# A change to a kernel

A Trainium2 kernel in raw Bass. Each change is traced through the code before it is run; then its result is given, and at the end why.

## The inputs

The reference program's inputs, by name, type and shape:

~~~text
x: float32 [32, 128, 128]
fside_Bx1x1024x16_0: float32 [32, 1, 128, 16]
cond_1024: float32 [32, 128]
L0_cond_W: float32 [128, 128]
L0_cond_fc_bias: float32 [128]
L0_attn_c: float32 [16, 64, 8]
L0_attn_Wq: float32 [128, 128]
L0_attn_bq: float32 [128]
L0_attn_Wk: float32 [128, 128]
L0_attn_bk: float32 [128]
L0_attn_Wv: float32 [128, 128]
L0_attn_bv: float32 [128]
L0_attn_Wo: float32 [128, 128]
L0_attn_bo: float32 [128]
L0_attn_rel_table: float32 [127, 16]
L0_cond2_W: float32 [128, 256]
L0_cond2_b: float32 [128]
L0_cond2_alpha: float32 [128]
L0_ffn_Wg: float32 [8, 128]
L0_ffn_ln_scale: float32 [8, 128]
L0_ffn_ln_bias: float32 [8, 128]
L0_ffn_W1: float32 [8, 128, 32]
L0_ffn_b1: float32 [8, 32]
L0_ffn_W2: float32 [8, 32, 128]
L0_ffn_b2: float32 [8, 128]
L1_cond_Wx: float32 [128, 512]
L1_cond_Wh: float32 [128, 512]
L1_cond_b: float32 [512]
L1_attn_omega: float32 [64, 64]
L1_attn_wq: float32 [1024, 128]
L1_attn_wk: float32 [1024, 128]
L1_attn_wv: float32 [1024, 128]
L1_attn_wo: float32 [128, 1024]
L1_attn_bo: float32 [128]
L1_cond2_Wx: float32 [128, 512]
L1_cond2_Wh: float32 [128, 512]
L1_cond2_b: float32 [512]
L1_ffn_Wr: float32 [128, 16]
L1_ffn_br: float32 [16]
L1_ffn_W1: float32 [16, 128, 128]
L1_ffn_b1: float32 [16, 128]
L1_ffn_g1: float32 [16, 128]
L1_ffn_be1: float32 [16, 128]
L1_ffn_W2: float32 [16, 128, 128]
L1_ffn_b2: float32 [16, 128]
L2_cond_Wx: float32 [128, 512]
L2_cond_Wh: float32 [128, 512]
L2_cond_b: float32 [512]
L2_attn_W_q: float32 [128, 128]
L2_attn_W_dkv: float32 [128, 32]
L2_attn_W_uk: float32 [32, 128]
L2_attn_W_uv: float32 [32, 128]
L2_attn_W_o: float32 [128, 128]
L2_attn_ln_gamma: float32 [32]
L2_attn_ln_beta: float32 [32]
L2_cond2_W_z: float32 [128, 128]
L2_cond2_U_z: float32 [128, 128]
L2_cond2_C_z: float32 [128, 128]
L2_cond2_b_z: float32 [128]
L2_cond2_W_r: float32 [128, 128]
L2_cond2_U_r: float32 [128, 128]
L2_cond2_C_r: float32 [128, 128]
L2_cond2_b_r: float32 [128]
L2_cond2_W: float32 [128, 128]
L2_cond2_U: float32 [128, 128]
L2_cond2_C: float32 [128, 128]
L2_cond2_b: float32 [128]
L2_ffn_ew: float32 [6, 3]
L2_ffn_act_w: float32 [6]
L2_ffn_We: float32 [20, 128, 128]
L2_ffn_be: float32 [20, 128]
L2_ffn_Wq: float32 [6, 128, 128]
L2_ffn_Wk: float32 [6, 128, 128]
L2_ffn_Wv: float32 [6, 128, 128]
L2_ffn_Wo: float32 [6, 128, 128]
L2_ffn_ln_g: float32 [128]
L2_ffn_ln_b: float32 [128]
L3_cond_weight: float32 [128, 128]
L3_attn_Wq: float32 [128, 128]
L3_attn_Wk: float32 [128, 128]
L3_attn_Wv: float32 [128, 128]
L3_attn_Wo: float32 [128, 128]
L3_cond2_router_W: float32 [256, 8]
L3_cond2_router_bias: float32 [8]
L3_cond2_w1: float32 [128, 256]
L3_cond2_w3: float32 [128, 256]
L3_cond2_w2: float32 [256, 128]
L3_cond2_W1e: float32 [8, 128, 128]
L3_cond2_W2e: float32 [8, 128, 128]
L3_ffn_Wp: float32 [128, 128]
L3_ffn_sim_matrix: float32 [8, 128]
L3_ffn_temperature: float32 []
L3_ffn_W1: float32 [8, 128, 512]
L3_ffn_b1: float32 [8, 512]
L3_ffn_W2: float32 [8, 512, 128]
L3_ffn_b2: float32 [8, 128]
~~~

## The kernel

This version passes the check below. Parts that the changes do not touch are left out, as marked.

~~~python
import math
from contextlib import ExitStack, contextmanager
import numpy as np
import concourse.bass as bass
from concourse import mybir
F32 = mybir.dt.float32
ALU = mybir.AluOpType
ACT = mybir.ActivationFunctionType
AX_X = mybir.AxisListType.X
P = 128
NB = 32
NTOK = NB * P
# ... lines 13 to 50 left out
class Core:
    def __init__(self, nc, ctx):
# ... lines 53 to 57 left out
        self.gates = ctx.enter_context(nc.sbuf_tensor("gates", [P, NB * 16], F32))
# ... lines 59 to 63 left out
        self.const = View(self.ctile, "const")
# ... lines 65 to 70 left out
    before = nc.snapshot_sems()
# ... lines 72 to 82 left out
def past(eng, sem, value):
    if not isinstance(value, int) or value > 0:
        eng.wait_ge(sem, value)
def tok(t, n):
    return bass.ds(t, n)
def low_rank_stage(core, dram, rel):
    nc, w, ps = core.nc, core.pack(0), core.ps
    with stage_scope(nc) as ctx:
        sb = lambda name, shape: ctx.enter_context(nc.sbuf_tensor("lr_" + name, shape, F32))
# ... lines 92 to 104 left out
            sp.dma_start(core.ctile[:, :], dram["const"]).then_inc(core.loaded["const"], 16)
# ... lines 106 to 108 left out
        def _(pool):
            pool.memset(core.fill[:, :], 0.0).then_inc(core.filled, 1)
            pool.wait_ge(core.loaded["f"], 16)
            def copy(b, p, first):
                if not first:
                    pool.wait_ge(gram_done, b - 1)
                pool.tensor_copy(factor[:, p, :], core.b[0:16, tok(b * P, P)]).then_inc(factor_ready, 1)
# ... lines 116 to 140 left out
        def _(dve):
# ... lines 142 to 150 left out
            def split_bias(h):
# ... lines 152 to 154 left out
                first, second = left[:, 0, :].unsqueeze(1), left[:, 1, :].unsqueeze(1)
# ... lines 156 to 158 left out
                dve.tensor_tensor(first, whole, parts[0], ALU.subtract).then_inc(split, 1)
                dve.wait_ge(split, done + 2)
                dve.tensor_copy(parts[1], first).then_inc(split, 1)
                dve.wait_ge(split, done + 3)
                dve.tensor_tensor(second, first, parts[1], ALU.subtract).then_inc(split, 1)
# ... lines 164 to 173 left out
        def _(act):
            act.wait_ge(shift_ready, 1)
            with act.Fori(0, NB // 2) as i:
                for p in range(2):
                    b = i * 2 + p
                    act.wait_ge(y_done, b + 1)
                    act.activation(core.a[:, tok(b * P, P)], ps[:, 2 + p, 0:P], ACT.Gelu,
                                   bias=shift[:, tok(b, 1)]).then_inc(gelu_done, 1)
def attention_stage(core, name, steps, unroll, heads, cfg, next_load=None):
    nc, ps, const = core.nc, core.ps, core.const
# ... lines 184 to 194 left out
    with stage_scope(nc) as ctx:
        sb = lambda n, shape: ctx.enter_context(nc.sbuf_tensor(f"{name}_{n}", shape, F32))
# ... lines 197 to 203 left out
        parts, tm, ident16 = [ctx.enter_context(nc.sbuf_tensor(f"{name}_{n}", [P, P], B16))
# ... lines 205 to 249 left out
        def _(pool):
# ... lines 251 to 253 left out
            pool.tensor_copy(pick[:, :, :], const("top_pick").unsqueeze(2).broadcast_to([P, 4, P])).then_inc(
# ... lines 255 to 261 left out
            def split_max(st):
                n = st.n
                tops, rest, none = [tile[:, :].rearrange("p (g t) -> p g t", g=4) for tile in (mt, left, nothing)]
                part = [parts[:, :].rearrange("p (g c) -> p g c", g=4)[:, :, 4 * k:4 * k + 4] for k in range(3)]
# ... lines 266 to 269 left out
                pool.tensor_tensor(part[0], tops, none, ALU.add).then_inc(s["split"], 1)
                pool.wait_ge(s["split"], n * 3 + 1)
                pool.tensor_tensor(rest, tops, part[0], ALU.subtract).then_inc(s["split"], 1)
                pool.wait_ge(s["split"], n * 3 + 2)
                pool.tensor_tensor(part[1], rest, none, ALU.add).then_inc(s["split"], 1)
                pool.wait_ge(s["split"], n * 3 + 3)
                pool.tensor_tensor(part[2], rest, part[1], ALU.subtract).then_inc(s["parts_ready"], 1)
# ... lines 277 to 493 left out
        def _(dve):
# ... lines 495 to 504 left out
            def normalise(st):
# ... lines 506 to 514 left out
                if not two:
                    dve.tensor_tensor(o[:, :].rearrange("p (h g d) -> p h g d", g=2, d=dh), by_tile(turned, 0, dh),
                                      scale.broadcast_to([P, 8, 2, dh]), ALU.mult).then_inc(s["context_ready"], 1)
                else:
                    tiles = turned.rearrange("p (g b r c) -> p g b r c", g=4, b=2, r=2)[:, :, :, :, 0:dh]
                    over = rs[:, :].rearrange("p (g b r) -> p g b r", g=4, b=2).unsqueeze(4)
                    dve.tensor_tensor(o[:, :].rearrange("p (b g r d) -> p g b r d", b=2, g=4, r=2), tiles,
                                      over.broadcast_to([P, 4, 2, 2, dh]), ALU.mult).then_inc(s["context_ready"], 1)
# ... lines 523 to 536 left out
def plain_attention(core, k, rel=None):
    w, const, ps = core.pack(k), core.const, core.ps
    with_bias = rel is not None
    def cfg(nc, ctx, s, name, qt, km, ot):
# ... lines 541 to 553 left out
        def pool(pool, st):
            n, m = st.n, st.m
            past(pool, s["v_done"], n - 1)
            pool.tensor_copy(src[:, m % 2, :], core.a[:, tok(n * P, P)]).then_inc(s["source_ready"], 1)
# ... lines 558 to 573 left out
        def dve_k(dve, st, bank, head_mask):
            n, m = st.n, st.m
            dve.wait_ge(s["qk_done"], n + 1)
            dve.scalar_tensor_tensor(out=km[:, m % 2, :, :], in0=ps[:, bank, P:2 * P].unsqueeze(1).broadcast_to([P, 4, P]),
                                     scalar=bk, in1=head_mask.unsqueeze(2).broadcast_to([P, 4, P]),
                                     op0=ALU.add, op1=ALU.mult).then_inc(s["k_ready"], 1)
        def dve_out(dve, st, bank):
            n, m = st.n, st.m
            xb = core.x[:, tok(n * P, P)]
# ... lines 583 to 586 left out
        if with_bias:
            def bias_turned(pe, out, g):
                for part in range(3):
                    pe.matmul(out, ident16[:, :], rel[:, part, g * BANK:(g + 1) * BANK].rearrange(
                        "p (t j) -> p t j", t=4), start=(part == 0), stop=False, skip_group_check=True)
# ... lines 592 to 601 left out
AHEAD = 4
# ... lines 603 to 618 left out
def in_group(bank, k, gates=1):
    return bank[:, 0:gates * AHEAD * NB].rearrange("p (g t b) -> p g t b", g=gates, t=AHEAD)[:, :, k % AHEAD, :]
# ... lines 621 to 624 left out
class Wave:
    def __init__(self, i, c):
        self.i, self.c = i, c
    def s(self, offset=0):
        return self.i * WAVE_PERIOD + (self.c + offset)
    def every4(self, lag):
# ... lines 631 to 637 stand in the diff
    with eng.Fori(0, (last - first) // WAVE_PERIOD) as i:
        for c in range(first, first + WAVE_PERIOD):
            body(Wave(i, c), False)
    for c in range(last, end):
        body(Wave(0, c), True)
FIRST_LAG, FIRST_KNOWN = 16, 28
def leaky_experts_lstm_stage(core, next_load):
    nc, ps, const = core.nc, core.ps, core.const
    w, v = core.pack(1), core.pack(2)
    NE, NH = 8, 256
    ALL, TURN, OUT = 4, 5, 6
    HIDDEN, ROUTED, UNITS, TURNED, OUTPUT = 4, 5, 7, 9, 10
    NEWTON = 12
    I32, B16 = mybir.dt.int32, mybir.dt.bfloat16
    FILLS = (2, 3, 2, 3)
    with stage_scope(nc) as ctx:
        sb = lambda n, shape, t=F32: ctx.enter_context(nc.sbuf_tensor(f"first_{n}", shape, t))
        sem = lambda n: nc.alloc_semaphore("first_" + n)
        ring = sb("leaky_states", [P, WAVE_PERIOD, NB])
        leak, half_b = sb("leak_twice", [P, 1]), sb("half_bias", [P, 1])
        gl, gz, pre_act = (sb(n, [P, 1, NB]) for n in ("leaky_tanh", "gz", "pre_act"))
        rhs = sb("router_centre_hidden", [P, NE + P + NH])
# ... lines 660 to 662 left out
        lg, hot, g = sb("scores", [P, NE]), sb("hot", [P, NE]), sb("gate", [P, P])
        best, first = sb("best", [P, 1]), sb("first", [P, 1])
        sq = sb("square", [P, P + 1])
        var, half_var, inv, part = (sb(n, [P, 1]) for n in ("variance", "half_variance", "inverse", "part"))
# ... lines 667 to 675 left out
        pick = sb("gate_pick", [96, 4, AHEAD, NB], B16)
        s = {n: sem(n) for n in [
# ... lines 678 to 680 left out
            "hot_ready", "unit_ready", "masked_ready", "turn_done", "gelu_ready", "gt_ready", "out_done", "stored",
            "z_done", "th_ready", "parts", "c_ready", "gate_ready", "tc_ready", "h_ready", "const_ready"]}
        block = ctx.enter_context(nc.Block())
        def tile_at(st, lag, known):
            if (st.c - lag) % 4 or known and not 0 <= (st.c - lag) // 4 < NB:
                return None
            return st.every4(lag)
# ... lines 688 to 691 left out
        def run(eng, body):
            wave_loop(eng, body, FIRST_KNOWN, P - AHEAD, P + FIRST_LAG)
        def ring_tile(st, lag):
            m = (st.c - lag) // 4 % 4
            return ring[:, 4 * m:4 * m + 4, :].rearrange("p t b -> p (t b)")
        def leaky_state(st):
            return const("cond").unsqueeze(1) if st.c == 0 else ring[:, (st.c - 1) % WAVE_PERIOD, :].unsqueeze(1)
# ... lines 699 to 702 left out
        def _(pool):
# ... lines 704 to 706 left out
            def newton(tile):
                at = tile * NEWTON
# ... lines 709 to 711 left out
                for r in range(3):
                    pool.tensor_tensor(part[:, :], inv[:, :], inv[:, :], ALU.mult).then_inc(s["newton"], 1)
                    pool.wait_ge(s["newton"], at + (4 * r + 2))
                    pool.tensor_tensor(part[:, :], part[:, :], half_var[:, :], ALU.mult).then_inc(s["newton"], 1)
                    pool.wait_ge(s["newton"], at + (4 * r + 3))
                    pool.tensor_tensor(part[:, :], part[:, :], newton_const[:, 1:2], ALU.add).then_inc(s["newton"], 1)
                    pool.wait_ge(s["newton"], at + (4 * r + 4))
                    last = pool.tensor_tensor(inv[:, :], inv[:, :], part[:, :], ALU.mult)
# ... lines 720 to 729 left out
        def _(pe):
            wait_pack(pe, core, 1)
            def leaky_pre(quad, base):
                lo = 2 + quad % 2
                pe.matmul(ps[:, lo, 0:AHEAD * NB].rearrange("p (t b) -> p t b", t=AHEAD), w("WzT"),
                          positions(core.x, base, AHEAD), start=True, stop=False, skip_group_check=True)
            def leaky(st):
                past(pe, s["leaky_ready"], st.s())
                lo = st.c % 4 * NB
                pe.matmul(ps[:, 2 + st.c // 4 % 2, lo:lo + NB].unsqueeze(1), w("WhT"), leaky_state(st), start=False,
                          stop=True, skip_group_check=True).then_inc(s["leaky_z_done"], 1)
            def lstm(st):
                past(pe, s["h_ready"], st.s(-FIRST_LAG))
                state = const("cond").unsqueeze(1) if st.c == FIRST_LAG else positions(core.a, st.s(-FIRST_LAG - 1))
# ... lines 744 to 748 left out
            def lstm_pre(st):
                k, bank = st.c % 4, (st.c // 4 + 1) % 2
                if k == 0:
                    pe.wait_ge(s["stored"], st.every4(FIRST_LAG - 4) + 1)
# ... lines 753 to 761 left out
            def hidden(st, tile):
# ... lines 763 to 767 left out
                pe.matmul(ps[:, ALL, 0:NE + P + NH], ring_tile(st, HIDDEN), rhs[:, :], start=True, stop=True).then_inc(
# ... lines 769 to 773 left out
                past(pe, s["gt_ready"], tile)
# ... lines 775 to 777 left out
            def output(tile):
                pe.wait_ge(s["gelu_ready"], tile + 1)
                pe.wait_ge(s["gt_ready"], tile + 1)
                past(pe, s["stored"], tile)
# ... lines 782 to 825 left out
        def _(act):
            act.wait_ge(s["leak_ready"], 2)
            def lstm_tanh(st):
                act.wait_ge(s["z_done"], st.s(1 - FIRST_LAG))
                act.activation(th[:, :, :], ps[:, st.c // 4 % 2, :].rearrange(
                    "p (g t b) -> p g t b", g=4, t=AHEAD)[:, :, st.c % 4, :], ACT.Tanh).then_inc(s["th_ready"], 1)
# ... lines 832 to 842 left out
            def square(tile):
# ... lines 844 to 846 left out
                act.activation(sq[:, 0:P], ps[:, ALL, NE:NE + P], ACT.Square, scale=P ** -0.5).then_inc(
                    s["square_ready"], 1)
                act.activation(lg[:, :], ps[:, ALL, 0:NE], ACT.Copy).then_inc(s["scores_ready"], 1)
            def gelu(tile):
# ... lines 851 to 853 left out
                act.activation(gt[:, :], ps[:, TURN, NH:NH + P], ACT.Copy).then_inc(s["gt_ready"], 1)
# ... lines 855 to 871 left out
        def _(dve):
# ... lines 873 to 883 left out
            def fold(st):
# ... lines 885 to 888 left out
                if st.c == 1:
                    dve.wait_ge(s["shifts_done"], 1)
                    dve.tensor_tensor(b1[:, :], ps[:, TURN, 0:2], w("b1"), ALU.add).then_inc(s["folded"], 1)
                    dve.tensor_copy(rhs[:, 0:NE], w("WgT")).then_inc(s["folded"], 1)
                    dve.tensor_copy(rhs[:, NE:NE + P], const("center")).then_inc(s["folded"], 1)
                if st.c == 2:
                    dve.wait_ge(s["folded"], 11)
                    dve.wait_ge(s["centred_done"], 1)
                    dve.tensor_copy(rhs[:, NE + P:], ps[:, ALL, 0:NH]).then_inc(s["folded"], 1)
# ... lines 898 to 903 left out
            def prepare(st):
                if st.c == 6:
                    for base in (0, 32, 64):
                        dve.tensor_copy(pick[base:base + 4, :, :, :], const("gate_pick", rows=4).rearrange(
                            "p (g b) -> p g b", g=4).unsqueeze(2).broadcast_to([4, 4, AHEAD, NB])).then_inc(
# ... lines 909 to 936 left out
            def state(st):
                dve.wait_ge(s["gate_ready"], st.s(1 - FIRST_LAG))
                dve.wait_ge(s["tc_ready"], st.s(1 - FIRST_LAG))
                dve.tensor_tensor(positions(core.a, st.s(-FIRST_LAG)), tc[:, :].unsqueeze(1), og[:, :].unsqueeze(1),
# ... lines 941 to 961 left out
            def route(tile):
                dve.wait_ge(s["scores_ready"], tile + 1)
                dve.tensor_reduce(best[:, :], lg[:, :], AX_X, ALU.max).then_inc(s["route"], 1)
                dve.wait_ge(s["route"], tile * 3 + 1)
                dve.scalar_tensor_tensor(out=hot[:, :], in0=lg[:, :], scalar=best[:, :], in1=const("tie8"),
                                         op0=ALU.is_equal, op1=ALU.mult).then_inc(s["route"], 1)
                dve.wait_ge(s["route"], tile * 3 + 2)
                dve.tensor_reduce(first[:, :], hot[:, :], AX_X, ALU.max).then_inc(s["route"], 1)
                dve.wait_ge(s["route"], tile * 3 + 3)
                past(dve, s["turn_done"], tile)
                dve.tensor_scalar(g[:, 0:NE], hot[:, :], first[:, :], None, ALU.is_equal).then_inc(s["hot_ready"], 1)
            def units(tile):
                dve.wait_ge(s["inv_ready"], tile + 1)
                past(dve, s["masked_ready"], tile)
                dve.scalar_tensor_tensor(out=u[:, :], in0=ps[:, ALL, NE + P:NE + P + NH], scalar=inv[:, :],
# ... lines 977 to 980 left out
                dve.tensor_tensor(um[:, :].rearrange("p (e h) -> p e h", e=NE),
                                  u[:, :].rearrange("p (e h) -> p e h", e=NE),
                                  g[:, 0:NE].unsqueeze(2).broadcast_to([P, NE, 32]), ALU.mult).then_inc(
                    s["masked_ready"], 1)
            def store(tile):
                dve.wait_ge(s["out_done"], tile + 1)
                xs = positions(core.x, tile * 4, AHEAD)
                dve.tensor_tensor(xs, ps[:, OUT, 0:P].rearrange("p (t b) -> p t b", t=AHEAD), xs, ALU.add).then_inc(
                    s["stored"], 1)
            def body(st, known):
# ... lines 991 to 1006 left out
                tile = tile_at(st, OUTPUT, known)
                if tile is not None:
                    store(tile)
                if known:
                    fold(st)
                    prepare(st)
            run(dve, body)
def lstm_experts_lstm_stage(core, dram):
    nc, ps, const = core.nc, core.ps, core.const
# ... lines 1016 to 1025 stand in the diff
    B16 = mybir.dt.bfloat16
    gates = core.gate(NE)
    with stage_scope(nc) as ctx:
        sb = lambda n, shape, t=F32: ctx.enter_context(nc.sbuf_tensor(f"wave_{n}", shape, t))
        sem = lambda n: nc.alloc_semaphore("wave_" + n)
        th = sb("gates_tanh", [P, 4, HALF])
        og, c2, fc, ic, tc = (sb(n, [P, HALF]) for n in ("output_gate", "c_twice", "fc", "ic", "tc"))
        hb = sb("state_by_batch", [P, P])
        ring = sb("states", [P, 2, WAVE_PERIOD, NB])
        xq = sb("inputs", [P, 2, 2, AHEAD * NB])
# ... lines 1036 to 1038 left out
        pick = sb("group_pick", [96, P], B16)
        w1 = sb("w1_centred", [P, NE * P])
        b1_parts = sb("b1_parts", [P, 3, NE])
        b1_left = sb("b1_left", [P, 2, NE])
        b1_half = sb("b1_half", [P, 3, NE], B16)
        b1_rows = sb("b1_rows", [P, NE * P], B16)
        ones = sb("ones", [P, P], B16)
# ... lines 1046 to 1053 stand in the diff
        newton_const = sb("newton_constants", [P, 2, 4])
        unit = sb("unit", [P, 1])
        u = sb("units", [P, 2, BANK])
        ht = sb("hidden_turned", [P, 2, BANK])
        acc = sb("acc", [P, 2, 4, P])
        two = sb("sum_of_two", [P, 2, P])
        total_in = sb("sum_of_four", [P, 2, P])
        gt = sb("gates_turned", [P, 2, P])
        s = {n: sem(n) for n in [
# ... lines 1063 to 1065 left out
            "logits_done", "lg_ready", "route", "dist_tanh", "gates_ready", "gt_done", "gt_ready",
            "h_done", "square_ready", "summed", "eps_ready", "const_ready", "shift_ready", "guess_ready", "newton",
            "inv_ready", "unit_ready", "turn_done", "gelu_ready", "y_done", "y_added", "two_ready", "sum_ready",
            "total_done", "stored"]}
        block = ctx.enter_context(nc.Block())
        def item(st, lag, known):
            if known and not 0 <= st.c - lag < 4 * NB:
                return None
            return st.s(-lag), st.every4(lag), (st.c - lag) % 4
# ... lines 1075 to 1084 stand in the diff
            return [j for j in range(2) if 0 <= st.c - WAVE_LAG * (1 - j) < P]
        def half_of(tile, name, half):
            return tile(name).rearrange("p (g f) -> p g f", g=4)[:, :, half * HALF:(half + 1) * HALF]
        def quad(st):
            m = st.c // 4 % 4
            return slice(4 * m, 4 * m + 4)
# ... lines 1091 to 1094 left out
        def _(pool):
# ... lines 1096 to 1099 left out
            unit_quad = unit[:, :].unsqueeze(2).broadcast_to([P, AHEAD, NB])
            def input_quad(j, time, parity):
                xs = positions(core.x, time, AHEAD)
                pool.tensor_tensor(xq[:, j, parity, :].rearrange("p (t b) -> p t b", t=AHEAD), xs,
                                   unit_quad, ALU.mult).then_inc(s["x_earlier" if j else "x_later"], 1)
            def inputs(st, known):
# ... lines 1106 to 1108 left out
                if not known or 0 <= st.c + 4 - WAVE_LAG < P:
                    pool.wait_ge(s["stored"], st.every4(WAVE_LAG - 4) + 1)
                    input_quad(0, st.s(4 - WAVE_LAG), (st.c // 4 + 1) % 2)
            def keep(time, m):
                states = ring[:, 0, 4 * m:4 * m + 4, :]
                pool.tensor_tensor(positions(core.a, time, AHEAD), states, unit_quad, ALU.mult).then_inc(s["kept"], 1)
            def source(st, tile):
                m = (st.c - HSRC) // 4 % 4
                pool.wait_ge(s["h_ready"], tile * 4 + 4)
                states = ring[:, 1, 4 * m:4 * m + 4, :]
                pool.tensor_tensor(src[:, m, :].rearrange("p (t b) -> p t b", t=AHEAD), states,
                                   unit_quad, ALU.mult).then_inc(s["source_ready"], 1)
            def tile_gates(tile, m, group):
                pool.wait_ge(s["gates_ready"], group + 1)
                past(pool, s["y_added"], tile * 4 - 4)
                past(pool, s["gt_done"], tile - 1)
                pool.tensor_copy(g[:, m, 0:NE].unsqueeze(1), gates[:, tok(tile, 1), :]).then_inc(s["g_ready"], 1)
            def newton(n, q):
                m, at = q % 2, n * NEWTON
                hv, y, z = half_var[:, m, :], inv[:, m, :], part[:, m, :]
# ... lines 1129 to 1150 left out
            def body(st, known):
                it = item(st, UNIT, known)
                if it is not None:
                    newton(it[0], it[2])
                it = item(st, SUM, known)
                if it is not None and it[2] == 3:
                    tile_sum(it[0], it[1], (st.c - SUM) // 4 % 2)
                if st.c % 4 == 0:
                    inputs(st, known)
                tile = tile_at(st, KEPT, known)
                if tile is not None:
                    pool.wait_ge(s["h_ready"], st.s(-3))
                    keep(st.s(-KEPT), (st.c // 4 - 1) % 4)
                tile = tile_at(st, HSRC, known)
                if tile is not None:
                    past(pool, s["h_done"], tile * 4 - 12)
# ... lines 1167 to 1177 stand in the diff
            def bias(st, known):
                early = known and st.c + 1 < WAVE_LAG
                if known and st.c + 1 in (0, WAVE_LAG):
                    pe.wait_ge(s["halved"], 3 if early else 6)
                    pe.wait_ge(s["bias_ready"], 4 if early else 5)
                pe.matmul(ps[:, (st.c + 1) % 2, :], pick[0:68, :], bias_w[0:68, int(early), :].unsqueeze(
                    1).broadcast_to([68, 2, 4 * HALF]), start=True, stop=False, skip_group_check=True)
# ... lines 1185 to 1189 left out
            def inputs(st, known):
                js = running(st, known)
                if st.c % 4 == 0:
                    if 0 in js:
                        pe.wait_ge(s["x_later"], st.every4(WAVE_LAG) + 1)
# ... lines 1195 to 1200 left out
            def recurrent(st, known):
                past(pe, s["h_ready"], st.s())
                for half in range(2):
                    for j in running(st, known):
                        first = known and st.c == WAVE_LAG * (1 - j)
                        state = const("cond") if first else ring[:, j, (st.c - 1) % WAVE_PERIOD, :]
# ... lines 1207 to 1212 left out
            def fold(st):
# ... lines 1214 to 1219 left out
                if st.c == 4:
                    pe.wait_ge(s["folded"], 1)
                    pe.matmul(ps[:, FOLD_BIAS, 0:NE], const("center"), w("b1"), start=True, stop=True).then_inc(
                        s["fold_done"], 1)
                if st.c == 7:
                    pe.wait_ge(s["split"], 6)
                    pe.wait_ge(s["lg_ready"], 1)
                    pe.wait_ge(s["folded"], NQ + 1)
                    for e in range(NE):
                        last = pe.matmul(ps[0:3, FOLD[e // 4], (e % 4) * P:(e % 4 + 1) * P], b1_parts[:, :, e],
                                         const("ident"), start=True, stop=True)
                    last.then_inc(s["rows_done"], 1)
                if st.c == 16:
# ... lines 1233 to 1240 stand in the diff
                    pe.wait_ge(s["rows_ready"], 2)
                pe.matmul(ps[:, SIDE, 0:NE], ring[:, 1, 4 * m:4 * m + 4, :].rearrange("p t b -> p (t b)"), w("Wr"),
# ... lines 1243 to 1249 stand in the diff
            def total(st, tile):
# ... lines 1251 to 1257 stand in the diff
            def hidden(st, n, tile, q):
                if q == 0:
                    pe.wait_ge(s["source_ready"], tile + 1)
                past(pe, s["unit_ready"], n - 1)
                bank = HBANK + q % 2
                pe.matmul(ps[:, bank, :], ones[:, :], b1_rows[:, q * CHUNK:(q + 1) * CHUNK], start=True, stop=False,
                          skip_group_check=True)
                pe.matmul(ps[:, bank, :], src[:, (st.c - HID) // 4 % 4, :], w1[:, q * CHUNK:(q + 1) * CHUNK], start=False,
# ... lines 1266 to 1280 left out
            def fill_ends(st):
                if st.c < HID:
                    fill_clock(pe, core, 4, TURN)
                if st.c >= HID + 4 * NB + 2:
                    pe.wait_ge(s["unit_ready"], 4 * NB - 1)
                    fill_clock(pe, core, 4, HBANK)
            def body(st, known):
                recurrent(st, known)
                it = item(st, HID, known)
# ... lines 1290 to 1294 left out
                if later.c < P + WAVE_LAG:
# ... lines 1296 to 1299 left out
                tile = tile_at(st, LOGITS, known)
                if tile is not None:
                    logits(st, tile)
                tile = tile_at(st, GTURN, known)
                if tile is not None:
                    gates_turn(st, tile)
                it = item(st, TURNED, known)
                if it is not None:
                    turn(it[0], it[2])
                tile = tile_at(st, TOTAL, known)
                if tile is not None:
                    total(st, tile)
                it = item(st, OUTPUT, known)
# ... lines 1313 to 1320 left out
        def _(act):
# ... lines 1322 to 1344 left out
            def state(st, known):
                if st.c % 4 == 0:
                    if not known or WAVE_PERIOD <= st.c < P + WAVE_PERIOD:
                        act.wait_ge(s["source_ready"], st.every4(WAVE_PERIOD) + 1)
                    if not known or WAVE_LAG + WAVE_PERIOD <= st.c:
                        act.wait_ge(s["kept"], st.every4(WAVE_LAG + WAVE_PERIOD) + 1)
                act.wait_ge(s["turned_ready"], st.s(1))
                act.activation(ring[:, :, st.c % WAVE_PERIOD, :], ps[:, STATE, 0:2 * NB].rearrange(
                    "p (j b) -> p j b", j=2), ACT.Copy).then_inc(s["h_ready"], 1)
            def gates_kept(st, tile):
                m = (st.c - GTURN) // 4 % 2
                act.wait_ge(s["gt_done"], tile + 1)
                past(act, s["total_done"], tile - 1)
                act.activation(gt[0:NE, m, :], ps[0:NE, SIDE, 0:P], ACT.Copy).then_inc(s["gt_ready"], 1)
            def distance(group):
                act.wait_ge(s["route"], group * ROUTING + 12)
                act.activation(dist[:, :], dist[:, :], ACT.Tanh, scale=0.5).then_inc(s["dist_tanh"], 1)
            def body(st, known):
                gate_tanh(st)
                cell_tanh(st)
                group = group_at(st, 2, known)
                if group is not None:
                    distance(group)
                it = item(st, HID, known)
                if it is not None:
                    square(it[0], it[2])
                tile = tile_at(st, GTURN, known)
                if tile is not None:
                    gates_kept(st, tile)
                turned = item(st, TURNED, known)
# ... lines 1375 to 1381 left out
        def _(dve):
# ... lines 1383 to 1420 left out
            def fold(st):
# ... lines 1422 to 1425 left out
                if st.c == 4:
                    dve.wait_ge(s["fold_done"], NQ + 1)
                    dve.tensor_copy(b1_left[:, 0, :], ps[:, FOLD_BIAS, 0:NE]).then_inc(s["folded"], 1)
# ... lines 1429 to 1431 left out
                    for part_ in range(3):
                        link(dve.tensor_copy(b1_half[:, part_, :], left[part_]))
                        if part_ < 2:
                            link(dve.tensor_tensor(left[part_ + 1], left[part_], b1_half[:, part_, :], ALU.subtract))
# ... lines 1436 to 1443 left out
                if st.c == WAVE_LAG - 1:
# ... lines 1445 to 1460 left out
                dve.wait_ge(s["tc_ready"], st.s(1))
                for half in range(2):
                    rows = slice(half * HALF, (half + 1) * HALF)
                    last = dve.tensor_tensor(hb[rows, rows], tc[rows, :], og[rows, :], ALU.mult)
                last.then_inc(s["batch_ready"], 1)
            def logits(tile):
# ... lines 1467 to 1474 stand in the diff
                if at == 1:
                    routed(dve.tensor_tensor(hot[:, :, :], values, over(top), ALU.is_equal))
                if at == 2:
                    routed(dve.tensor_tensor(hot[:, :, :], hot[:, :, :], tie, ALU.mult))
                if at == 3:
                    routed(dve.tensor_reduce(best[:, :], hot[:, :, :], AX_X, ALU.max))
# ... lines 1481 to 1487 stand in the diff
                done = group * ROUTING + (6 * part_ + at)
# ... lines 1489 to 1498 stand in the diff
                                                        in1=values, op0=ALU.mult, op1=ALU.add))
                if part_ == 1:
                    pick_best(at, work[:, :, :], m2, hot2, routed)
                    if at == 5:
                        past(dve, s["gates_ready"], group)
                        routed(dve.tensor_tensor(dist[:, :], m1[:, :], m2[:, :], ALU.subtract))
                if part_ == 2:
                    if at == 0:
                        routed(dve.tensor_tensor(work[:, :, :], hot1[:, :, :], hot2[:, :, :], ALU.subtract))
                    if at == 1:
                        routed(dve.tensor_tensor(hot1[:, :, :], hot1[:, :, :], hot2[:, :, :], ALU.add))
                    if at == 2:
                        dve.wait_ge(s["dist_tanh"], group + 1)
                        routed(dve.tensor_tensor(work[:, :, :], work[:, :, :], over(dist), ALU.mult))
# ... lines 1513 to 1519 stand in the diff
                past(dve, s["inv_ready"], n - 1)
                dve.tensor_reduce(half_var[:, q % 2, :], sq[:, q % 2, :, :], AX_X, ALU.add).then_inc(s["summed"], 1)
            def guess(n, q):
                dve.wait_ge(s["summed"], n + 1)
                dve.tensor_scalar(shifted[:, q % 2, :], half_var[:, q % 2, :].bitcast(I32), 1, None,
                                  ALU.logical_shift_right).then_inc(s["shift_ready"], 1)
# ... lines 1526 to 1529 left out
            def units(n, q):
                dve.wait_ge(s["inv_ready"], n + 1)
                past(dve, s["turn_done"], n - 1)
                dve.tensor_tensor(u[:, q % 2, :].rearrange("p (e j) -> p e j", e=4),
                                  ps[:, HBANK + q % 2, :].rearrange("p (e j) -> p e j", e=4),
                                  inv[:, q % 2, :].unsqueeze(2).broadcast_to([P, 4, P]), ALU.mult).then_inc(
                    s["unit_ready"], 1)
            def add(st, n, tile, q):
                m = (st.c - OUTPUT) // 4 % 2
# ... lines 1539 to 1552 left out
            def store(tile):
                dve.wait_ge(s["total_done"], tile + 1)
                xs = positions(core.x, tile * 4, AHEAD)
                dve.tensor_tensor(xs, ps[:, SIDE, 0:P].rearrange("p (t b) -> p t b", t=AHEAD), xs, ALU.add).then_inc(
                    s["stored"], 1)
            def body(st, known):
# ... lines 1559 to 1561 left out
                tile = tile_at(st, LOGITS, known)
# ... lines 1563 to 1566 left out
                it = item(st, HID, known)
# ... lines 1568 to 1573 left out
                it = item(st, UNIT, known)
# ... lines 1575 to 1577 left out
                tile = tile_at(st, TOTAL, known)
                if tile is not None:
                    store(tile)
                it = item(st, OUTPUT, known)
# ... lines 1582 to 1587 left out
def gru_stage(core, next_load=None):
    nc, w, ps, const = core.nc, core.pack(5), core.ps, core.const
    with stage_scope(nc) as ctx:
        sb = lambda n, shape: ctx.enter_context(nc.sbuf_tensor(f"gru_{n}", shape, F32))
# ... lines 1592 to 1601 left out
        def state(t):
            return start_state[:, :, :] if isinstance(t, int) and t == 0 else positions(core.a, t - 1)
# ... lines 1604 to 1608 left out
        def _(pe):
# ... lines 1610 to 1615 left out
            def pre(base, parity, which):
                bank, x_w = ((R, "Wr"), (Z, "Wz"), (CAND, "W"))[which]
                out = ps[:, bank + parity, 0:AHEAD * NB].rearrange("p (t b) -> p t b", t=AHEAD)
                pe.matmul(out, const("ident"), shift[:, which:which + 1, :].broadcast_to([P, AHEAD, NB]), start=True,
                          stop=False, skip_group_check=True)
                pe.matmul(out, w(x_w), positions(core.x, base, AHEAD), start=False, stop=False,
                          skip_group_check=True)
            def recurrent(k):
                parity, lo = k // AHEAD % 2, k % AHEAD * NB
# ... lines 1625 to 1689 left out
def norm_stage(core, name, k, src, dst, m, lhs, mean, eps, gamma=None, beta=None, add_to=None, prepare=None):
    nc, ps, const = core.nc, core.ps, core.const
    with stage_scope(nc) as ctx:
        sb = lambda n, shape: ctx.enter_context(nc.sbuf_tensor(f"{name}_{n}", shape, F32))
# ... lines 1694 to 1708 left out
        def _(pe):
# ... lines 1710 to 1712 left out
            def centre(c, p):
                past(pe, s["centred_ready"], c - 1)
                pe.matmul(ps[0:m, p, :], lhs, src[:, tok(c * CHUNK, CHUNK)], start=True, stop=True).then_inc(
# ... lines 1716 to 1781 left out
def pick_first_best(dve, link, values, tie, ne, best, hot, n=NB):
# ... lines 1783 to 1787 left out
def router_stage(core, name, k, src, ne, router, gate_fn, gates, extra=None, act_fn=None, pe_first=None, next_load=None):
    nc, ps = core.nc, core.ps
    with stage_scope(nc) as ctx:
        sb = lambda n, shape: ctx.enter_context(nc.sbuf_tensor(f"{name}_{n}", shape, F32))
# ... lines 1792 to 1826 left out
def expert_stage(core, name, k, ne, gates, hidden, out_rhs, depth, rows_of, b2=None, shared=None, finish=None,
                 next_load=None, setup=None, n_hidden=None):
    nc, ps, const = core.nc, core.ps, core.const
    nj = n_hidden
    slots = 2 * max(depth, 1) if depth > 1 else 3
    with stage_scope(nc) as ctx:
        sb = lambda n, shape: ctx.enter_context(nc.sbuf_tensor(f"{name}_{n}", shape, F32))
# ... lines 1834 to 1838 left out
        s = {n: sem(n) for n in ["g_ready", "gt_done", "gt_ready", "init_done", "h_done", "h_ready", "y_done",
# ... lines 1840 to 1852 left out
        def _(pool):
            def one(c):
                past(pool, s["y_added"], c * ne)
                pool.tensor_copy(g[:, :, :], gates[:, bass.ds(c * 4, 4), :]).then_inc(s["g_ready"], 1)
# ... lines 1857 to 1860 left out
        def _(pe):
# ... lines 1862 to 1867 left out
            def one(c):
                if "pe_first" in hidden:
                    hidden["pe_first"](pe, c, bufs)
                if b2 is not None:
# ... lines 1872 to 1876 left out
                    pe.wait_ge(s["gt_ready"], c + 1)
# ... lines 1878 to 1906 left out
        def _(act):
            wait_pack(act, core, k)
            users = [max([e for e in range(ne) if first_tile(e) <= j < first_tile(e) + depth]) for j in range(nj)]
            def one(c):
                if "act_first" in hidden:
                    hidden["act_first"](act, c, bufs)
                if b2 is not None:
                    act.wait_ge(s["gt_done"], c + 1)
                    past(act, s["init_done"], c)
                    act.activation(gt[:, :, :], ps[0:ne, 4, :].rearrange("p (t j) -> p t j", t=4),
                                   ACT.Copy).then_inc(s["gt_ready"], 1)
# ... lines 1918 to 1927 left out
        def _(dve):
            wait_pack(dve, core, k)
            def one(c):
# ... lines 1931 to 1946 left out
                finish(dve, c, ps[:, 4, :]).then_inc(s["stored"], 1)
# ... lines 1948 to 1958 left out
def layer3_gates(core):
    w = core.pack(7)
    def extra(sb, sem):
        b = dict(lg=sb("scores", [P, NB, 8]), best=sb("best", [P, NB]), work=sb("work", [P, NB, 8]),
                 hot=sb("hot", [P, NB, 8]), hot2=sb("hot2", [P, NB, 8]), low=sb("low", [P, NB]),
                 cond_ready=sem("cond_ready"), second=w("rT"))
        def pool(pool):
            pool.tensor_copy(core.b[:, :].rearrange("p (b t) -> p b t", t=P),
                             core.const("cond").unsqueeze(2).broadcast_to([P, NB, P])).then_inc(b["cond_ready"], 1)
# ... lines 1968 to 1975 left out
    def gate_fn(dve, link, logits, gates, logits_done, act_done, dve_ready, b, sb):
        lg, best, work, hot, hot2, low = (b[n] for n in ("lg", "best", "work", "hot", "hot2", "low"))
# ... lines 1978 to 2035 left out
def cosine_gates(core):
    w, ps, const = core.pack(7), core.ps, core.const
# ... lines 2038 to 2059 left out
    def act_fn(act, ps_, logits_done, act_done, dve_ready, b):
# ... lines 2061 to 2071 left out
        act.activation(b["work"][:, :, :], b["work"][:, :, :], ACT.Exp).then_inc(act_done, 1)
    def gate_fn(dve, link, logits, gates, logits_done, act_done, dve_ready, b, sb):
        lg, best, work, hot, hot2 = (b[n] for n in ("lg", "best", "work", "hot", "hot2"))
# ... lines 2075 to 2099 left out
        dve.tensor_tensor(work[:, :, :], lg[:, :, :], bc(best), ALU.subtract).then_inc(dve_ready, 1)
# ... lines 2101 to 2113 left out
def linear_attention_stage(core, next_load=None):
    nc, w, ps, const = core.nc, core.pack(2), core.ps, core.const
# ... lines 2116 to 2121 left out
    with stage_scope(nc) as ctx:
        sb = lambda n, shape: ctx.enter_context(nc.sbuf_tensor(f"lin_{n}", shape, F32))
# ... lines 2124 to 2160 left out
        def _(pool):
            def body(p):
                st = p[0]
                if st is not None and st.m == 0:
                    past(pool, s["v_done"], st.n - NP)
                    pool.tensor_copy(src[:, slot(st), :], core.a[:, tok(st.u * P, P)]).then_inc(s["source_ready"], 1)
# ... lines 2167 to 2275 left out
        def _(dve):
# ... lines 2277 to 2294 left out
            def normalise(st):
# ... lines 2296 to 2305 left out
                dve.tensor_tensor(o[:, st.m % 2, :, :].rearrange("p a (h d) -> p (a h) d", h=2), total[:, :, 0:DH],
                                  inv[:, :].unsqueeze(2).broadcast_to([P, HEADS, DH]), ALU.mult).then_inc(
# ... lines 2308 to 2326 left out
    nc, w, ps, const = core.nc, core.pack(4), core.ps, core.const
# ... lines 2328 to 2338 left out
def latent_attention(core):
    w, const, ps = core.pack(4), core.const, core.ps
    def cfg(nc, ctx, s, name, qt, km, ot):
        sb = lambda n, shape: ctx.enter_context(nc.sbuf_tensor(f"{name}_{n}", shape, F32))
# ... lines 2343 to 2361 left out
        def pool(pool, st):
            n, m = st.n, st.m
            past(pool, s["v_done"], n - 1)
            pool.tensor_copy(src[:, m % 2, :], core.a[:, tok(n * P, P)]).then_inc(s["source_ready"], 1)
            pool.tensor_copy(lat[:, m % 2, :], core.b[0:32, tok(n * P, P)]).then_inc(s["source_ready"], 1)
# ... lines 2367 to 2377 left out
        def dve_k(dve, st, bank, head_mask):
            n, p = st.n, st.m % 2
            both = lambda lo: ps[:, bank, lo:lo + 2 * P].rearrange("p (t j) -> p t j", t=2)
            over = lambda c: const(c).unsqueeze(1).broadcast_to([P, 2, P])
# ... lines 2382 to 2384 left out
            dve.tensor_tensor(even[:, :, :], both(0), over("cos"), ALU.mult).then_inc(rotated, 1)
            dve.tensor_tensor(odd[:, :, :], both(2 * P), over("sin"), ALU.mult).then_inc(rotated, 1)
# ... lines 2387 to 2390 left out
            dve.tensor_tensor(km[:, p, :, :], key[:, :].unsqueeze(1).broadcast_to([P, 4, P]),
                              head_mask.unsqueeze(2).broadcast_to([P, 4, P]), ALU.mult).then_inc(s["k_ready"], 1)
# ... lines 2393 to 2430 left out
def cell_attention(core, comp, comp_bias, edge, edge_bias, turn):
    w, const, ps = core.pack(5), core.const, core.ps
    def cfg(nc, ctx, s, name, qt, km, ot):
# ... lines 2434 to 2445 left out
        def pool(pool, st):
            if st.m < PAIRS:
                past(pool, s["qk_done"], st.n - (2 * PAIRS - 1))
                pool.tensor_copy(node(st.m, 0), core.a[:, tok(st.u * (2 * P * PAIRS) + st.m * (2 * P), 2 * P)]).then_inc(
# ... lines 2450 to 2492 left out
        sb = lambda n, shape: ctx.enter_context(nc.sbuf_tensor("cellw_" + n, shape, F32))
# ... lines 2494 to 2501 left out
    nc, w, ps, const = core.nc, core.pack(6), core.ps, core.const
    with stage_scope(nc) as ctx:
        sb = lambda n, shape: ctx.enter_context(nc.sbuf_tensor(f"mod_{n}", shape, F32))
# ... lines 2505 to 2574 left out
def program(nc, dram, out):
    with ExitStack() as ctx:
# ... lines 2577 to 2594 left out
        with ExitStack() as end:
            stored = end.enter_context(nc.semaphore("stored"))
            block = end.enter_context(nc.Block())
            @block.sync
            def _(sp):
                sp.dma_start(out, core.x[:, :]).then_inc(stored, 16)
                sp.wait_ge(stored, 16)
def host_layout(i):
    f = np.float32
    part = np.arange(P)
# ... lines 2605 to 2628 left out
    c["tie16"] = np.tile(np.arange(16, 0, -1).astype(f), (P, 1))
# ... lines 2630 to 2706 left out
~~~

## The check

Each version is built for the chip and then run in the instruction-level simulator with its race detector on. The run must end, and the outputs must be finite and agree with the reference within bounds. A version can fail by a data race, a semaphore race, a deadlock, NaN or inf, wrong values, a read of memory that it has not written, or a refusal by the build. The simulator fills memory that was never written with NaN and refuses most reads of bytes that still belong to an earlier tile. The race detector takes semaphore waits and drains, with what follows from them, as order. Queue order serves between TensorE's matmuls and transposes, except in the row-tile case below; on another engine it does not order a compute instruction's write after an earlier compute instruction's read, whatever the distance. It also counts as data races, when nothing orders them, two engines on one PSUM bank and 32-partition quadrant, reads included; two matmuls from different row tiles of one tiling mode into one bank and quadrant; and two Pool instructions in which different Q7 cores both read or both write the same 16 partitions, the cores being counted from each operand's start partition. A wait on an engine's compute instruction covers its earlier compute instructions. Most reads of SBUF or PSUM bytes last written under another tensor's name are refused, padding included.

## Change 1, to the kernel above

~~~diff
--- before.py
+++ after.py
@@ -631,7 +631,7 @@
         return self.i * (WAVE_PERIOD // 4) + (self.c - lag) // 4
     def group(self, lag):
         return self.i + (self.c - lag) // WAVE_PERIOD
-WAVE_PERIOD, WAVE_LAG, WAVE_FIRST, WAVE_LAST = 16, 32, 44, P - AHEAD
+WAVE_PERIOD, WAVE_LAG, WAVE_FIRST, WAVE_LAST = 16, 24, 44, P - AHEAD
 def wave_loop(eng, body, first=WAVE_FIRST, last=WAVE_LAST, end=P + WAVE_LAG):
     for c in range(first):
         body(Wave(0, c), True)
@@ -1016,10 +1016,10 @@
     packs = [core.pack(4), core.pack(3)]
     w = core.pack(3)
     NE, NQ = 16, 4
-    HID, UNIT, TURNED, OUTPUT, SUM, TOTAL, LOGITS, GTURN, ROUTE = 18, 19, 20, 21, 22, 26, 5, 24, 18
+    HID, UNIT, TURNED, OUTPUT, SUM, TOTAL, LOGITS, GTURN, ROUTE = 10, 11, 12, 13, 14, 18, 5, 16, 10
     STATE, SIDE, HBANK, TURN, OUT = 2, 3, 4, 6, 7
-    HSRC, GSRC, KEPT = 14, 20, WAVE_LAG + AHEAD + 3
-    NEWTON, ROUTING = 11, 16
+    HSRC, GSRC, KEPT = 6, 12, WAVE_LAG + AHEAD + 3
+    NEWTON, ROUTING, PAIR = 11, 16, 2 * AHEAD
     FOLD, FOLD_BIAS = (3, 7, 4, 5), 3
     HALF = P // 2
     I32 = mybir.dt.int32
@@ -1046,8 +1046,8 @@
         src = sb("src", [P, 4, P])
         g = sb("gate", [P, 2, P])
         lg = sb("logits", [P, NB, NE])
-        m1, m2, best, dist = (sb(n, [P, 4]) for n in ("first", "second", "best", "distance"))
-        hot1, hot2, work = (sb(n, [P, 4, NE]) for n in ("hot1", "hot2", "work"))
+        m1, m2, best, dist = (sb(n, [P, 2]) for n in ("first", "second", "best", "distance"))
+        hot1, hot2, work = (sb(n, [P, 2, NE]) for n in ("hot1", "hot2", "work"))
         sq = sb("square", [P, 2, 4, P + 1])
         half_var, inv, part = (sb(n, [P, 2, 4]) for n in ("half_variance", "inverse", "part"))
         shifted = sb("variance_shifted", [P, 2, 4], I32)
@@ -1075,10 +1075,12 @@
         def tile_at(st, lag, known):
             it = item(st, lag, known)
             return it[1] if it is not None and it[2] == 0 else None
+        def pair_of(st, lag):
+            return st.i * (WAVE_PERIOD // PAIR) + (st.c - lag) // PAIR
         def group_at(st, part, known):
             if known and not ROUTE <= st.c - part < ROUTE + P:
                 return None
-            return st.group(ROUTE) if (st.c - ROUTE) % WAVE_PERIOD == part else None
+            return pair_of(st, ROUTE) if (st.c - ROUTE) % PAIR == part else None
         def running(st, known):
             if not known:
                 return [0, 1]
@@ -1167,11 +1169,11 @@
                     source(st, tile)
                 tile = tile_at(st, GSRC, known)
                 if tile is not None:
-                    tile_gates(tile, (st.c - GSRC) // 4 % 2, st.group(GSRC))
+                    tile_gates(tile, (st.c - GSRC) // 4 % 2, pair_of(st, GSRC))
             input_quad(1, 0, 0)
             wave_loop(pool, body)
             pool.wait_ge(s["h_ready"], P + WAVE_LAG)
-            keep(P - AHEAD, 3)
+            keep(P - AHEAD, ((P + WAVE_LAG) // AHEAD - 1) % 4)
         @block.tensor
         def _(pe):
             wait_pack(pe, core, 3)
@@ -1233,8 +1235,8 @@
                     pe.wait_ge(s["rows_ready"], 2)
             def logits(st, tile):
                 m = (st.c - LOGITS) // 4 % 4
-                past(pe, s["gt_ready"], tile - 4)
-                past(pe, s["stored"], tile - 5)
+                past(pe, s["gt_ready"], tile - 2)
+                past(pe, s["stored"], tile - 3)
                 if st.c == LOGITS:
                     pe.wait_ge(s["folded"], NQ + 1)
                 if st.c == LOGITS + 4:
@@ -1243,7 +1245,7 @@
                           start=True, stop=True).then_inc(s["logits_done"], 1)
             def gates_turn(st, tile):
                 pe.wait_ge(s["g_ready"], tile + 1)
-                pe.wait_ge(s["lg_ready"], tile + 5 if not isinstance(tile, int) or tile + 5 < NB else NB)
+                pe.wait_ge(s["lg_ready"], tile + 3 if not isinstance(tile, int) or tile + 3 < NB else NB)
                 past(pe, s["stored"], tile)
                 pe.transpose(ps[:, SIDE, 0:P], g[:, (st.c - GTURN) // 4 % 2, :], const("ident")).then_inc(
                     s["gt_done"], 1)
@@ -1251,7 +1253,7 @@
                 m = (st.c - TOTAL) // 4 % 2
                 pe.wait_ge(s["sum_ready"], tile + 1)
                 pe.wait_ge(s["gt_ready"], tile + 1)
-                pe.wait_ge(s["lg_ready"], tile + 6 if not isinstance(tile, int) or tile + 6 < NB else NB)
+                pe.wait_ge(s["lg_ready"], tile + 4 if not isinstance(tile, int) or tile + 4 < NB else NB)
                 pe.matmul(ps[:, SIDE, 0:P], w("b2"), gt[:, m, :], start=True, stop=False)
                 pe.matmul(ps[:, SIDE, 0:P], total_in[:, m, :], const("ident"), start=False, stop=True).then_inc(
                     s["total_done"], 1)
@@ -1467,8 +1469,8 @@
                 dve.wait_ge(s["logits_done"], tile + 1)
                 dve.tensor_tensor(lg[:, tok(tile, 1), :], ps[:, SIDE, 0:NE].unsqueeze(1), w("br").unsqueeze(1),
                                   ALU.add).then_inc(s["lg_ready"], 1)
-            over = lambda t: t[:, :].unsqueeze(2).broadcast_to([P, 4, NE])
-            tie = const("tie16").unsqueeze(1).broadcast_to([P, 4, NE])
+            over = lambda t: t[:, :].unsqueeze(2).broadcast_to([P, 2, NE])
+            tie = const("tie16").unsqueeze(1).broadcast_to([P, 2, NE])
             def pick_best(at, values, top, hot, routed):
                 if at == 0:
                     routed(dve.tensor_reduce(top[:, :], values, AX_X, ALU.max))
@@ -1481,7 +1483,7 @@
                 if at == 4:
                     routed(dve.tensor_tensor(hot[:, :, :], hot[:, :, :], over(best), ALU.is_equal))
             def route(st, known, at):
-                part_ = (st.c - ROUTE) % WAVE_PERIOD
+                part_ = (st.c - ROUTE) % PAIR
                 group = group_at(st, part_, known) if part_ < 3 else None
                 if group is None or (part_, at) == (2, 5):
                     return
@@ -1489,10 +1491,10 @@
                 if part_ or at:
                     dve.wait_ge(s["route"], done)
                 routed = lambda ins: ins.then_inc(s["route"], 1)
-                values = lg[:, tok(group * 4, 4), :]
+                values = lg[:, tok(group * 2, 2), :]
                 if part_ == 0:
                     if at == 0:
-                        dve.wait_ge(s["lg_ready"], group * 4 + 4)
+                        dve.wait_ge(s["lg_ready"], group * 2 + 2)
                     pick_best(at, values, m1, hot1, routed)
                     if at == 5:
                         routed(dve.scalar_tensor_tensor(out=work[:, :, :], in0=hot1[:, :, :], scalar=-1.0e30,
@@ -1513,7 +1515,7 @@
                     if at == 3:
                         routed(dve.tensor_tensor(hot1[:, :, :], hot1[:, :, :], work[:, :, :], ALU.add))
                     if at == 4:
-                        dve.tensor_scalar(gates[:, tok(group * 4, 4), :], hot1[:, :, :], 0.5, None,
+                        dve.tensor_scalar(gates[:, tok(group * 2, 2), :], hot1[:, :, :], 0.5, None,
                                           ALU.mult).then_inc(s["gates_ready"], 1)
             def sums(n, q):
                 dve.wait_ge(s["square_ready"], n + 1)
~~~

### Trace

1. The diff, in order.
   - WAVE_LAG goes 32→24, so `end=P + WAVE_LAG` is 152.
   - HID, UNIT, TURNED, OUTPUT, SUM, TOTAL, GTURN, ROUTE, HSRC and GSRC drop by 8. LOGITS stays 5, KEPT becomes 31, and PAIR = 8 is new.
   - Scratch `m1, m2, best, dist, hot1, hot2, work` covers 2 tiles, not 4.
   - `pair_of` replaces `st.group` in `group_at` and `tile_gates`.
   - The final `keep` slot becomes a formula.
   - PE waits on `gt_ready`, `stored` and `lg_ready` around bank SIDE=3 are renumbered.
   - `over`, `tie`, `values`, the `lg_ready` wait and the `gates` write work per pair.

2. Does the loop still divide and stay in the general case? (124-44)/16 = 5 trips, covering c=44..123. The largest lag is KEPT=31 and the first `kept` wait is at c=40, both below 44. `running` returns [0, 1]: 24 ≤ c < 128 holds. The tail is c=124..151. The last output item is at 13+127=140 and the last total at 18+124=142, so all items fit.

3. Does the later LSTM's ring slot still match `keep`? Time 0..3 is c=24..27, slots 8..11, m=2. At c=31, `(st.c // 4 - 1) % 4` = 6%4 = 2, and the wait `h_ready >= st.s(-3)` is 28, which covers c=27. At c=47, time is 16 (c=40..43, slots 8..11), and 10%4 = 2. At c=151, time is 120 (c=144..147, slots 0..3), and 36%4 = 0. The final keep has time 124, c=148..151, slots 4..7. `((152)//4 - 1) % 4` = 37%4 = 1, after `h_ready` 152. All agree.

4. Can ACT overwrite a slot before `keep`? At c=40 it waits `kept >= every4(40)+1` = 1, and slots 8..11 are then free. For the earlier half, c=16 waits `source_ready` 1. The source copy is now at c=6 after `h_ready` 4, reading slots 0..3. The last such wait, at c=140, needs 32, and tile 31 is copied at c=6+124=130. No cycle arises: Pool is asked for work far before c=16.

5. Inputs of the later LSTM: at c=20 Pool waits `stored >= every4(20)+1` = 1, then writes parity (5+1)%2 = 0. The store of tile 0 is at DVE c=18. For c=24 PE waits `x_later >= 1`. The slot index of its read is in a left-out line; the lag of 24 is six quads, even as eight was, so a parity rule by c//4 is kept. The last quad is c=144, needing `stored` 32, and tile 31 is stored at c=142.

6. Early work: HID=10 now precedes PE's `if st.c == 16` wait on `rows_ready`. Is `b1_rows` read unordered at c=10? `logits` at `st.c == LOGITS + 4` = 9 issues `pe.wait_ge(s["rows_ready"], 2)`, and tile 1's logits exist at c=9. PE has therefore waited before hidden at c=10. FOLD banks 3, 7, 4, 5, written at c=7 and read into the rows, are freed by the same wait. `w1` is covered by `folded` NQ+1 at c=5 and c=7. The zeroing of the other `b1_rows` partitions and the constants `ones` and `eps` is in left-out lines, so it stays undecided.

7. At c=23 PE `bias` waits `halved` 6 and `bias_ready` 5. DVE also has a branch `if st.c == WAVE_LAG - 1`, which moves along. The producers' bodies are left out, so whether one sits at a fixed c above 23 cannot be seen. `recurrent` picks `const("cond")` at c=24 for j=0, so no unwritten ring state is meant to be read there.

8. Pair routing: ROUTE=10, and pair p has parts at c=10+8p, 11+8p and 12+8p. Pair 0 waits `lg_ready` 2; DVE copies logits 0 and 1 at c=5 and c=9. Pair 5 is at c=50. In trip i the index is i*2 + 5, and 16 waves are two pairs. Pair 15 is at c=130; c=138 fails `< ROUTE + P`, so 16 pairs run. It needs `lg_ready` 32, and logits 31 is at c=129.

9. Route counts: parts 0 and 1 add 6 each. Part 2 adds 4, with at=4 going to `gates_ready`. The total is 16 = ROUTING. ACT waits group*16+12, then DVE waits `dist_tanh` group+1. The next pair follows after 8 waves: can its `hot1` write at at=1 race the previous `tensor_scalar` read? It waits route group*16+1, whose producer is a later DVE instruction than that read, and a wait covers earlier ones. The at=0 write goes to `m1`, last read by the `dist` subtract, already waited on. Closed. Shapes [P,2,16] match `over`, `tie` and `values`.

10. `tile_gates`: tile 0 at c=12 has pair (12-12)//8 = 0, so `gates_ready` 1. Tile 1 at c=16 has pair 0. Tile 2 at c=20 has pair 1, made at DVE c=20. Tile 31 at c=136 has pair 15. The `g` slot reuse wait `y_added >= tile*4-4` covers tile-2, whose last add is at c=8+4·tile, before c=12+4·tile.

11. Bank 3, one user after another.
   - Logits t is at 5+4t. The last transpose before it is at 4+4t, tile t-3, so `gt_ready` t-2 is needed and written. The last total is at 2+4t, tile t-4, so `stored` t-3 is needed and written.
   - Transpose s is at 16+4s. The last logits is at 13+4s, tile s+2, so `lg_ready` s+3. The last total is s-1, so `stored` s.
   - Total u is at 18+4u. The last logits is at 17+4u, tile u+3, so `lg_ready` u+4. Transpose u gives `gt_ready` u+1.
   All match. Inside the loop the largest tile is 26, so 29 and 30 stay below 32; the tail is capped at NB.

12. Early logits 2 at c=13 has no total or transpose before it, only logits 1. DVE's read of logits 1 at c=9 precedes its `state` products for later waves. These lead through `batch_ready`, the turn and `h_ready`, which PE waits for in `recurrent`. The bank is thus ordered there.

13. ACT's `gt` slot: `total_done >= tile-1` covers tile-2. PE `fill_ends` starts at c=140 after `unit_ready` 127, which frees bank 4 (n=126, q=2); n=127 is in bank 5. Below c=10 the fill goes to bank 6, unused until TURNED at 12.

14. Weighing: slots, parities, semaphore counts and bank order all agree. The riskiest new access is the hidden matmul at c=10 on `b1_rows` and bank 4, closed by the `rows_ready` wait in `logits` at c=9. Next is bank 3, closed by the renumbered waits. The left-out bias setup is the remaining doubt. The forecast is a pass.

Verdict before the run: it passes the check (chance of passing: 84 in 100).

### Result

The version passed the check. It also gave the right result on a Trainium2 chip.

## Why change 1 passed

A near version deadlocked:

~~~text
DeadlockException: Deadlock detected!
simulate(): machine quiescent with 10 timeline(s) still parked — deadlock:
  Core 0: PE waits for DVE, DVE waits for PE.
  The program has branches, so an instruction said to be still to come may never run.
  Core 0: PE is stuck at I-9519 (Matmult, kernel.py:1250): wave_lg_ready (Sem136) is 3 and must be >= 5. DVE I-13308 (TensorTensor, kernel.py:1470) would add 1, but comes 10 instructions after I-13295, where DVE is stuck; 12 more instructions would add to it.
[cut]
~~~

From that version to this one:

~~~diff
--- before.py
+++ after.py
@@ -1174,5 +1174,5 @@
             wave_loop(pool, body)
             pool.wait_ge(s["h_ready"], P + WAVE_LAG)
-            keep(P - AHEAD, 3)
+            keep(P - AHEAD, ((P + WAVE_LAG) // AHEAD - 1) % 4)
         @block.tensor
         def _(pe):
@@ -1236,6 +1236,6 @@
             def logits(st, tile):
                 m = (st.c - LOGITS) // 4 % 4
-                past(pe, s["gt_ready"], tile - 4)
-                past(pe, s["stored"], tile - 5)
+                past(pe, s["gt_ready"], tile - 2)
+                past(pe, s["stored"], tile - 3)
                 if st.c == LOGITS:
                     pe.wait_ge(s["folded"], NQ + 1)
@@ -1246,5 +1246,5 @@
             def gates_turn(st, tile):
                 pe.wait_ge(s["g_ready"], tile + 1)
-                pe.wait_ge(s["lg_ready"], tile + 5 if not isinstance(tile, int) or tile + 5 < NB else NB)
+                pe.wait_ge(s["lg_ready"], tile + 3 if not isinstance(tile, int) or tile + 3 < NB else NB)
                 past(pe, s["stored"], tile)
                 pe.transpose(ps[:, SIDE, 0:P], g[:, (st.c - GTURN) // 4 % 2, :], const("ident")).then_inc(
@@ -1254,5 +1254,5 @@
                 pe.wait_ge(s["sum_ready"], tile + 1)
                 pe.wait_ge(s["gt_ready"], tile + 1)
-                pe.wait_ge(s["lg_ready"], tile + 6 if not isinstance(tile, int) or tile + 6 < NB else NB)
+                pe.wait_ge(s["lg_ready"], tile + 4 if not isinstance(tile, int) or tile + 4 < NB else NB)
                 pe.matmul(ps[:, SIDE, 0:P], w("b2"), gt[:, m, :], start=True, stop=False)
                 pe.matmul(ps[:, SIDE, 0:P], total_in[:, m, :], const("ident"), start=False, stop=True).then_inc(
~~~

With `GTURN` at 16 and `LOGITS` at 5, the transpose of tile 0 runs at c=16. PE has then issued only logits 0, 1 and 2 (c=5, 9, 13), so `lg_ready` can reach 3.

The new line asks for `tile + 3`, which is 3 for tile 0. It is the most that can be met and also the least that by itself covers DVE's read of logits 2 from bank `SIDE`.

The near version kept `tile + 5`. For tile 0 it asks for 5, hence for logits 4, which PE issues only at c=21, behind the stuck transpose. The message says this: PE at the transpose, `wave_lg_ready` is 3 and must be >= 5, with PE and DVE each waiting for the other.

In the passing kernel the same line was right because `GTURN` was 24, after logits 4 at c=21.

The total has the same fault one step on. At c=18 logits 0 to 3 have been issued, so `tile + 4` fits. The old `tile + 6` would need logits 5 from c=25 (not run by itself, since the transpose stops first).

The rule comes from the code and the message: an in-order queue cannot wait for a count that only its own later matmul can lead to.

The trace in hindsight. The forecast was right.

Step 11 decided it. A recount gives the same figures: transpose s at 16+4s follows logits s+2, and total u at 18+4u follows logits u+3, so 3 and 4 are the exact offsets. The near version's deadlock confirms the transpose count.

Step 14 ranked the early hidden matmul first and bank 3 second; the near version's run shows the waits around bank 3 to be a place where this edit breaks if they are not renumbered.

Left-out lines carried part of steps 5 (the slot PE reads), 6 (zeroing and constants), 7 (bias setup) and 12 (the turn between `batch_ready` and `h_ready`). The pass settles these for the checker, and the right result on a chip agrees.

To carry over. When a software pipeline's lags are shortened but one stage keeps its lag, recount every wait between stages that share a PSUM bank and quadrant: where the counted work depends on the waiting engine's own instructions, the count must not exceed what those issued before that point can give, since a larger one waits on the queue's own later instruction; a smaller one is safe only where another wait, or a drain with what follows from it, already orders the last access.
